# A change to a kernel

A Trainium2 kernel in raw Bass. Each change is traced through the code before it is run; then its result is given, and at the end why.

## The inputs

The reference program's inputs, by name, type and shape:

~~~text
x: float32 [4, 128, 128, 128]
L0_conv_A_kernel: float32 [128, 7, 7]
L0_conv_B_kernel: float32 [128, 7, 7]
L0_conv_gate_A_kernel: float32 [128, 7, 7]
L0_conv_gate_B_kernel: float32 [128, 7, 7]
L0_conv_W_out: float32 [128, 128]
L0_conv_b_out: float32 [128]
L1_conv_wf0: float32 [128, 128]
L1_conv_uf0: float32 [128, 128]
L1_conv_bf0: float32 [128]
L1_conv_wf1: float32 [128, 128]
L1_conv_uf1: float32 [128, 128]
L1_conv_bf1: float32 [128]
L1_conv_wi: float32 [128, 128]
L1_conv_ui: float32 [128, 128]
L1_conv_bi: float32 [128]
L1_conv_wo: float32 [128, 128]
L1_conv_uo: float32 [128, 128]
L1_conv_bo: float32 [128]
L1_conv_wc: float32 [128, 128]
L1_conv_uc: float32 [128, 128]
L1_conv_bc: float32 [128]
~~~

## The kernel

This version passes the check below. Parts that the changes do not touch are left out, as marked.

~~~python
from contextlib import ExitStack
import numpy as np
import concourse.bass as bass
from concourse import mybir
F32 = mybir.dt.float32
F16 = mybir.dt.float16
BF16 = mybir.dt.bfloat16
I32 = mybir.dt.int32
ALU = mybir.AluOpType
ACT = mybir.ActivationFunctionType
P = 128
B, HW, C = 4, 128, 128
T = 8
NT = HW // T
TILES = NT * NT
PH = T * T
K = 7
HALO = K // 2
UP, TP = NT + 2, NT + 1
PLANE = UP * TP
XP = NT * TP + NT
XROW = XP + 1
GC = 4
G = C // GC
GN_EPS = 1e-5
SCAN_EPS = 1e-6
STEPS = 8
PLAIN = 1.0 - 0.5 ** STEPS
SROWS = HW + T - 1
DIAGS = 2 * HW - 1
GATES = ("f0", "f1", "i", "o", "c")
NSIG = 4
NG = len(GATES)
W_EXP = 13
EXPONENT = 0x7F800000
TINY = 2.0 ** -100
CORNER = 2 * K - 1
SLOTS = 4
CONV_RING = 3
STAT_AHEAD = 2
TAP_GROUPS = (3, 5, 7, 9, 11, 13, 15)
W_MAX_GROUP = 17
def hold(engine, sem, value, held):
    engine.wait_ge(sem, value)
    engine.sem_inc(held, 1)
def kept_buffers(nc, ctx):
    def sb(name, shape, dtype=F32):
        return ctx.enter_context(nc.sbuf_tensor(name, shape, dtype))
    return {
        "kernels": sb("kernels", [P, 2, K * K]),
        "tap_sum": sb("tap_sum", [P, 1]),
        "corner_conv": sb("corner_conv", [P, K, K * B]),
        "bias": sb("gate_bias", [P, NG]),
        "ps_scale": sb("ps_scale", [P, 1]),
        "w_split": sb("gate_w_split", [P, 2, 2, NG, P], F16),
        "w_bias": sb("gate_w_bias", [P, NSIG * P], BF16),
    }
def stage1(nc, keep, x_tiles, toeplitz, corner_x, corner_kernels, lstm_w, lstm_b, lstm_b_row, conv_out, stats_out):
    with ExitStack() as ctx:
        def sb(name, shape):
            return ctx.enter_context(nc.sbuf_tensor(name, shape, F32))
        def sem(name):
            return ctx.enter_context(nc.semaphore(name))
        x_in = [sb(f"x_in{s}", [P, GC, B, PLANE]) for s in range(SLOTS)]
        toep = [sb(f"toep{s}", [P, GC, 2, P]) for s in range(SLOTS)]
        gate = [sb(f"gate{s}", [P, B * TILES]) for s in range(2)]
        prod = [sb(f"prod{s}", [P, 2, B * TILES]) for s in range(2)]
        soft = [sb(f"soft{s}", [P, 2 * B * TILES]) for s in range(2)]
        all_ones = sb("all_ones", [P, P])
        bn = sb("bn", [P, B, 6])
        mv = sb("mv", [P, B, 2])
        dev = sb("dev", [P, B])
        ssq = sb("ssq", [P, B])
        var_eps = [sb(f"var_eps{s}", [P, B]) for s in range(2)]
        minus_half = sb("minus_half", [P, B])
        shift_scale = [sb(f"shift_scale{s}", [P, 2, B]) for s in range(SLOTS)]
        corner = sb("corner", [P, CORNER, CORNER * B])
        w = sb("gate_w", [P, 2 * NG * P])
        w_abs = sb("gate_w_abs", [P, 2 * NG * P])
        w_max = sb("w_max", [P, 4])
        w_scale = sb("w_scale", [P, 1])
        bias_row = sb("gate_bias_row", [P, NSIG * P])
        bias_rest = sb("gate_bias_rest", [P, 2, NSIG * P])
        bias_bf = ctx.enter_context(nc.sbuf_tensor("gate_bias_bf", [P, 3, NSIG * P], BF16))
        conv_ps = [ctx.enter_context(nc.psum_tensor(f"conv_ps{r}", [P, B * TILES], F32)) for r in range(CONV_RING)]
        mean_ps = ctx.enter_context(nc.psum_tensor("mean_ps", [P, 512], F32))
        ssq_ps = ctx.enter_context(nc.psum_tensor("ssq_ps", [P, 512], F32))
        x_loaded = [sem(f"x_loaded{s}") for s in range(SLOTS)]
        toep_loaded = [sem(f"toep_loaded{s}") for s in range(SLOTS)]
        conv_stored = [sem(f"conv_stored{s}") for s in range(2)]
        stats_stored = [sem(f"stats_stored{s}") for s in range(SLOTS)]
        ones_set = sem("ones_set")
        half_set = sem("half_set")
        held = sem("held")
        bn_done = sem("bn_done")
        part_mean = sem("part_mean")
        sum_mean = sem("sum_mean")
        dev_step = sem("dev_step")
        part_ssq = sem("part_ssq")
        sum_ssq = sem("sum_ssq")
        var_ready = sem("var_ready")
        rstd_ready = sem("rstd_ready")
        normed = sem("normed")
        conv_done = sem("conv_done")
        gate_done = sem("gate_done")
        prod_done = sem("prod_done")
        abs_done = sem("abs_done")
        exp_done = sem("exp_done")
        log_done = sem("log_done")
        soft_done = sem("soft_done")
        corner_loaded = sem("corner_loaded")
        w_loaded = sem("w_loaded")
        prepared = sem("prepared")
        w_part_max = sem("w_part_max")
        w_all_max = sem("w_all_max")
        block = ctx.enter_context(nc.Block())
        @block.sync
        def _(sp):
            def load(g):
                s = g % SLOTS
                used = GC * B * PLANE
                for half in range(2):
                    skip = half * (TP + 1)
                    src = x_tiles[g].rearrange("p c t -> p (c t)")[:, skip:used]
                    sp.dma_start(x_in[s][half * PH:(half + 1) * PH].rearrange("p c b t -> p (c b t)")[:, 0:used - skip],
                                 src).then_inc(x_loaded[s], 16)
                sp.dma_start(toep[s][:].rearrange("k c r m -> k (c r m)"), toeplitz[g]).then_inc(toep_loaded[s], 16)
            def store(g):
                s = g % SLOTS
                sp.wait_ge(rstd_ready, g + 1)
                sp.dma_start(stats_out[g:g + 1], shift_scale[s][0:1].rearrange("p k b -> p k b")
                             ).then_inc(stats_stored[s], 16)
                sp.wait_ge(soft_done, g + 1)
                sp.dma_start(conv_out[g * 2:g * 2 + 2].rearrange("q p t -> p q t"),
                             soft[g % 2][:].rearrange("p (q t) -> p q t", q=2)).then_inc(conv_stored[g % 2], 16)
            for g in range(2):
                load(g)
            sp.dma_start(corner[:], corner_x).then_inc(corner_loaded, 16)
            sp.dma_start(keep["kernels"][:], corner_kernels).then_inc(corner_loaded, 16)
            for g in range(2, SLOTS):
                load(g)
            sp.dma_start(w[:], lstm_w).then_inc(w_loaded, 16)
            sp.dma_start(keep["bias"][:], lstm_b).then_inc(w_loaded, 16)
            sp.dma_start(bias_row[:], lstm_b_row.partition_broadcast(P)).then_inc(w_loaded, 16)
            for g in range(G):
                if g + SLOTS < G:
                    sp.wait_ge(conv_done, GC * (g + 1))
                    load(g + SLOTS)
                if g >= 1:
                    store(g - 1)
            store(G - 1)
            for s in range(SLOTS):
                sp.wait_ge(stats_stored[s], 16 * (G // SLOTS))
            for s in range(2):
                sp.wait_ge(conv_stored[s], 16 * (G // 2))
        @block.gpsimd
        def _(pool):
            pool.memset(minus_half[:], -0.5).then_inc(half_set, 1)
            pool.wait_ge(half_set, 1)
            for g in range(G):
                s = g % SLOTS
                pool.wait_ge(var_ready, g + 1)
                if g >= SLOTS:
                    pool.wait_ge(stats_stored[s], 16 * (g // SLOTS))
                pool.tensor_tensor(shift_scale[s][:, 1, :], var_eps[g % 2][:], minus_half[:], ALU.pow
                                   ).then_inc(rstd_ready, 1)
                hold(pool, rstd_ready, g + 1, held)
                for b in range(B):
                    xs = x_in[s][:, :, b, 0:XP]
                    op = pool.tensor_scalar(xs, xs, shift_scale[s][:, 0, b:b + 1], shift_scale[s][:, 1, b:b + 1],
                                            ALU.add, ALU.mult)
                op.then_inc(normed, 1)
                if g == W_MAX_GROUP:
                    hold(pool, w_part_max, 1, held)
                    pool.partition_all_reduce(w_max[:, 1:2], w_max[:, 0:1], P, bass.bass_isa.ReduceOp.max
                                              ).then_inc(w_all_max, 1)
        @block.tensor
        def _(pe):
            def sum_of_means(g):
                pe.wait_ge(part_mean, g + 1)
                pe.matmul(mean_ps[:, 0:B], all_ones[:], mv[:, :, 0], start=True, stop=True).then_inc(sum_mean, 1)
            def sum_of_squares(g):
                pe.wait_ge(part_ssq, g + 1)
                pe.matmul(ssq_ps[:, 0:B], all_ones[:], ssq[:], start=True, stop=True).then_inc(sum_ssq, 1)
            def channel(g, c):
                m = g * GC + c
                if m >= CONV_RING:
                    pe.wait_ge(prod_done, m - CONV_RING + 1)
                for bb in range(0, B, 2):
                    for right in range(2):
                        rhs = tiles_of(x_in[g % SLOTS], c, bb, right)
                        mm = pe.matmul(conv_ps[m % CONV_RING][:, bb * TILES:(bb + 2) * TILES],
                                       toep[g % SLOTS][:, c, right, :], rhs, start=(right == 0), stop=(right == 1))
                mm.then_inc(conv_done, 1)
            pe.wait_ge(ones_set, 1)
            for g in range(STAT_AHEAD):
                sum_of_means(g)
                sum_of_squares(g)
            for g in range(G):
                pe.wait_ge(normed, g + 1)
                pe.wait_ge(toep_loaded[g % SLOTS], 16 * (g // SLOTS + 1))
                channel(g, 0)
                channel(g, 1)
                channel(g, 2)
                if g + STAT_AHEAD < G:
                    sum_of_means(g + STAT_AHEAD)
                channel(g, 3)
                if g + STAT_AHEAD < G:
                    sum_of_squares(g + STAT_AHEAD)
        @block.scalar
        def _(act):
            def sigmoid(g, c):
                m = g * GC + c
                main = slice(c % 2 * PH, c % 2 * PH + PH)
                other = slice(PH - c % 2 * PH, P - c % 2 * PH)
                act.wait_ge(conv_done, m + 1)
                act.activation(gate[c // 2][main], conv_ps[m % CONV_RING][other], ACT.Sigmoid).then_inc(gate_done, 1)
            def exp_log(g):
                act.preload_act_table_set("natural_log_exp_and_others")
                act.wait_ge(abs_done, g + 1)
                act.activation(soft[g % 2][:], soft[g % 2][:], ACT.Exp, scale=-1.0).then_inc(exp_done, 1)
                act.wait_ge(exp_done, g + 1)
                act.activation(soft[g % 2][:], soft[g % 2][:], ACT.Ln, bias=1.0).then_inc(log_done, 1)
            act.preload_act_table_set("sigmoid_and_others")
            for g in range(G):
                sigmoid(g, 0)
                sigmoid(g, 1)
                if g:
                    exp_log(g - 1)
                    act.preload_act_table_set("sigmoid_and_others")
                sigmoid(g, 2)
                sigmoid(g, 3)
            exp_log(G - 1)
        @block.vector
        def _(dve):
            def part_means(g):
                s = g % SLOTS
                dve.wait_ge(x_loaded[s], 32 * (g // SLOTS + 1))
                for b in range(B):
                    half = x_in[s][:, :, b, 0:NT * TP].rearrange("p c (u t) -> p c u t", t=TP)
                    op = dve.bn_stats(bn[:, b, :], half[:, :, 0:NT:2, 0:NT])
                op.then_inc(bn_done, 1)
                dve.wait_ge(bn_done, g + 1)
                for b in range(B):
                    op = dve.bn_aggr(mv[:, b, :], bn[:, b, :])
                op.then_inc(part_mean, 1)
            def part_squares(g):
                s = g % SLOTS
                dve.wait_ge(sum_mean, g + 1)
                if g >= SLOTS:
                    dve.wait_ge(normed, g - SLOTS + 1)
                    dve.wait_ge(stats_stored[s], 16 * (g // SLOTS))
                dve.tensor_scalar(shift_scale[s][:, 0, :], mean_ps[:, 0:B], -1.0 / P, None, ALU.mult
                                  ).then_inc(dev_step, 1)
                dve.wait_ge(dev_step, 3 * g + 1)
                dve.tensor_tensor(dev[:], mv[:, :, 0], shift_scale[s][:, 0, :], ALU.add).then_inc(dev_step, 1)
                dve.wait_ge(dev_step, 3 * g + 2)
                dve.tensor_tensor(dev[:], dev[:], dev[:], ALU.mult).then_inc(dev_step, 1)
                dve.wait_ge(dev_step, 3 * g + 3)
                dve.tensor_tensor(ssq[:], dev[:], mv[:, :, 1], ALU.add).then_inc(part_ssq, 1)
            def variance(g):
                dve.wait_ge(sum_ssq, g + 1)
                if g >= 2:
                    dve.wait_ge(rstd_ready, g - 1)
                dve.tensor_scalar(var_eps[g % 2][:], ssq_ps[:, 0:B], 1.0 / P, GN_EPS, ALU.mult, ALU.add
                                  ).then_inc(var_ready, 1)
            def multiply(g, c):
                m = g * GC + c
                main = slice(c % 2 * PH, c % 2 * PH + PH)
                dve.wait_ge(gate_done, m + 1)
                dve.tensor_tensor(prod[g % 2][main, c // 2], conv_ps[m % CONV_RING][main], gate[c // 2][main], ALU.mult
                                  ).then_inc(prod_done, 1)
            def flat(g):
                return prod[g % 2][:].rearrange("p q t -> p (q t)")
            def absolute(g):
                dve.wait_ge(prod_done, GC * (g + 1))
                if g >= 2:
                    dve.wait_ge(conv_stored[g % 2], 16 * (g // 2))
                dve.tensor_scalar(soft[g % 2][:].bitcast(I32), flat(g).bitcast(I32), 0x7FFFFFFF, None,
                                  ALU.bitwise_and).then_inc(abs_done, 1)
            def softplus(g):
                dve.wait_ge(log_done, g + 1)
                dve.scalar_tensor_tensor(out=soft[g % 2][:], in0=flat(g), scalar=0.0, in1=soft[g % 2][:],
                                         op0=ALU.max, op1=ALU.add).then_inc(soft_done, 1)
            chained = [0]
            def chain(op):
                chained[0] += 1
                op.then_inc(prepared, 1)
                dve.wait_ge(prepared, chained[0])
            def corner_taps(p):
                acc = keep["corner_conv"]
                if p == 0:
                    dve.wait_ge(corner_loaded, 32)
                    dve.tensor_reduce(keep["tap_sum"][:], keep["kernels"][:, 1, :], mybir.AxisListType.X, ALU.add)
                for q in range(K):
                    src = corner[:, K - 1 - p:2 * K - 1 - p, (K - 1 - q) * B:(2 * K - 1 - q) * B]
                    tap = keep["kernels"][:, 1, p * K + q:p * K + q + 1]
                    if p == q == 0:
                        chain(dve.tensor_scalar(acc[:], src, tap, None, ALU.mult))
                    else:
                        chain(dve.scalar_tensor_tensor(out=acc[:], in0=src, scalar=tap, in1=acc[:],
                                                       op0=ALU.mult, op1=ALU.add))
            def largest_weights():
                dve.wait_ge(w_loaded, 48)
                chain(dve.tensor_scalar(w_abs[:].bitcast(I32), w[:].bitcast(I32), 0x7FFFFFFF, None, ALU.bitwise_and))
                dve.tensor_reduce(w_max[:, 0:1], w_abs[:], mybir.AxisListType.X, ALU.max).then_inc(w_part_max, 1)
                dve.memset(keep["w_bias"][:], 0.0)
            def weight_scale():
                dve.wait_ge(w_all_max, 1)
                chain(dve.tensor_scalar(w_max[:, 2:3], w_max[:, 1:2], TINY, None, ALU.max))
                chain(dve.tensor_scalar(w_max[:, 3:4].bitcast(I32), w_max[:, 2:3].bitcast(I32), EXPONENT, None,
                                        ALU.bitwise_and))
                chain(dve.reciprocal(w_max[:, 2:3], w_max[:, 3:4]))
                chain(dve.tensor_scalar(w_scale[:], w_max[:, 2:3], 2.0 ** W_EXP, None, ALU.mult))
                chain(dve.tensor_scalar(keep["ps_scale"][:], w_max[:, 3:4], 2.0 ** -W_EXP, None, ALU.mult))
            def split_weights():
                chain(dve.tensor_scalar(w[:], w[:], w_scale[:, 0:1], None, ALU.mult))
                hi, lo = (keep["w_split"][:, q].rearrange("p a g m -> p (a g m)") for q in range(2))
                chain(dve.tensor_copy(hi, w[:]))
                chain(dve.tensor_tensor(lo, w[:], hi, ALU.subtract))
            def split_bias():
                chain(dve.tensor_scalar(bias_row[:], bias_row[:], w_scale[:, 0:1], None, ALU.mult))
                chain(dve.tensor_copy(bias_bf[:, 0], bias_row[:]))
                chain(dve.tensor_tensor(bias_rest[:, 0], bias_row[:], bias_bf[:, 0], ALU.subtract))
                chain(dve.tensor_copy(bias_bf[:, 1], bias_rest[:, 0]))
                chain(dve.tensor_tensor(bias_rest[:, 1], bias_rest[:, 0], bias_bf[:, 1], ALU.subtract))
                chain(dve.tensor_copy(bias_bf[:, 2], bias_rest[:, 1]))
                for q in range(3):
                    row = slice(32 * q, 32 * q + 1)
                    op = dve.tensor_copy(keep["w_bias"][row, :], bias_bf[row, q])
                chain(op)
            def extra(g):
                if g in TAP_GROUPS:
                    corner_taps(TAP_GROUPS.index(g))
                elif g == W_MAX_GROUP:
                    largest_weights()
                elif g == W_MAX_GROUP + 4:
                    weight_scale()
                elif g == W_MAX_GROUP + 5:
                    split_weights()
                elif g == W_MAX_GROUP + 6:
                    split_bias()
            dve.memset(all_ones[:], 1.0).then_inc(ones_set, 1)
            for g in range(STAT_AHEAD):
                part_means(g)
                part_squares(g)
                variance(g)
            for g in range(G):
                multiply(g, 0)
                if g + STAT_AHEAD < G:
                    part_means(g + STAT_AHEAD)
                multiply(g, 1)
                extra(g)
                if g:
                    softplus(g - 1)
                multiply(g, 2)
                if g + STAT_AHEAD < G:
                    part_squares(g + STAT_AHEAD)
                multiply(g, 3)
                absolute(g)
                if g + STAT_AHEAD < G:
                    variance(g + STAT_AHEAD)
            softplus(G - 1)
def tiles_of(x, c, b, right):
    rows = x[:, c, b:b + 2, right * TP:(right + NT) * TP].rearrange("p b (u t) -> p b u t", t=TP)
    return rows[:, :, :, 0:NT]
CHUNK = T // 2
CHUNKS = 2 * T
RING = 4
BANKS = 4
UNITS = CHUNKS * CHUNK // 2
S_LEN = (T - 1) * 2 * HW + T - 1 + HW * HW
def corner_phases(chunk):
    i, half = divmod(chunk, 2)
    if i <= HALO:
        th, row = 0, i + HALO
    elif i >= T - HALO:
        th, row = NT - 1, i - (T - HALO)
    else:
        return None
    if half == 0:
        return th, row, 0, HALO, HALO + 1, 0
    return th, row, 1, 0, HALO, NT - 1
def stage2(nc, keep, ln, conv, stats, x_res, w_out, b_out, group_mean, x2_skewed, x2_last):
    with ExitStack() as ctx:
        def sb(name, shape):
            return ctx.enter_context(nc.sbuf_tensor(name, shape, F32))
        def sem(name):
            return ctx.enter_context(nc.semaphore(name))
        h_in = [sb(f"h_in{s}", [P, CHUNK, TILES]) for s in range(RING)]
        x_in = [sb(f"xr_in{s}", [P, CHUNK * TILES]) for s in range(RING)]
        skewed = [sb("skewed0", [P, S_LEN]), x2_last]
        w_raw = sb("w_raw", [P, P])
        w_plain = sb("w_plain", [P, P])
        eps_col = sb("eps_col", [P, 1])
        b_col = sb("b_col", [P, 1])
        bias = sb("bias2", [P, 1])
        gn = sb("gn", [P, 2, B])
        shift = sb("shift", [P, B])
        zed = sb("zed", [P, K * K * B])
        cc = sb("cc", [P, K * K * B])
        cc4 = sb("cc4", [P, K * K * B])
        factor = sb("factor", [P, K, K, B])
        avg = sb("avg", [P, P])
        bn = sb("bn2", [P, B, UNITS, 6])
        mv = sb("mv2", [P, B, 2])
        dev = sb("dev2", [P, B])
        var_eps = sb("var_eps2", [P, B])
        minus_half = sb("minus_half2", [P, B])
        ps = [ctx.enter_context(nc.psum_tensor(f"y_ps{s}", [P, 2 * TILES], F32)) for s in range(BANKS)]
        small_ps = ctx.enter_context(nc.psum_tensor("small_ps", [P, 512], F32))
        small_loaded = sem("small_loaded")
        gn_loaded = sem("gn_loaded")
        h_loaded = [sem(f"h_loaded{s}") for s in range(RING)]
        x_loaded = [sem(f"xr_loaded{s}") for s in range(RING)]
        stored = [sem(f"skewed_stored{s}") for s in range(2)]
        weights_ready = sem("weights_ready")
        bias_ps = sem("bias_ps")
        prep = sem("prep")
        corner_gate = sem("corner_gate")
        corner_sig = sem("corner_sig")
        corner_a = sem("corner_a")
        factor_ready = sem("factor_ready")
        held = sem("held2")
        patch = sem("patch")
        patched = sem("patched")
        y_done = sem("y_done")
        y_used = sem("y_used")
        folded = sem("folded")
        stat_ps = sem("stat_ps")
        stat_step = sem("stat_step2")
        var_ready = sem("var_ready2")
        ln_ready = sem("ln_ready")
        acc = keep["corner_conv"]
        block = ctx.enter_context(nc.Block())
        GRANT = 2 * RING
        IMAGES = 2
        TURNS = B // IMAGES
        def patches_before(chunk):
            return sum(corner_phases(c) is not None for c in range(chunk))
        PATCHES = patches_before(CHUNKS)
        @block.sync
        def _(sp):
            for q in range(2):
                sp.dma_start(gn[:, q, :], stats[:, q, :].unsqueeze(1).broadcast_to([G, GC, B])
                             ).then_inc(gn_loaded, 16)
            sp.dma_start(w_raw[:], w_out).then_inc(small_loaded, 16)
            sp.dma_start(avg[:], group_mean).then_inc(small_loaded, 16)
            sp.dma_start(b_col[:], b_out).then_inc(small_loaded, 16)
            with sp.Fori(0, TURNS) as turn:
                for image in range(IMAGES):
                    b = turn * IMAGES + image
                    for chunk in range(CHUNKS):
                        s = chunk % RING
                        sp.wait_ge(y_used, (b * CHUNKS + chunk) * 2 + (GRANT - 2 * RING + 2))
                        sp.dma_start(h_in[s][:], conv[:, chunk * CHUNK:(chunk + 1) * CHUNK, bass.ds(b, 1), :]
                                     .rearrange("c j b t -> c (j b) t")).then_inc(h_loaded[s], 16)
                        sp.dma_start(x_in[s][:], x_res[bass.ds(b, 1), :, chunk * CHUNK * TILES:(chunk + 1) * CHUNK * TILES]
                                     .rearrange("b c t -> (b c) t")).then_inc(x_loaded[s], 16)
        @block.tensor
        def _(pe):
            pe.wait_ge(weights_ready, 1)
            pe.matmul(small_ps[:, 0:1], w_plain[:], eps_col[:], start=True, stop=True).then_inc(bias_ps, 1)
            with pe.Fori(0, TURNS) as turn:
                for image in range(IMAGES):
                    for chunk in range(CHUNKS):
                        n = (turn * IMAGES + image) * CHUNKS + chunk
                        if corner_phases(chunk) is None:
                            pe.wait_ge(h_loaded[chunk % RING],
                                       ((turn * IMAGES + image) * (CHUNKS // RING) + chunk // RING + 1) * 16)
                        else:
                            pe.wait_ge(patched, (turn * IMAGES + image) * PATCHES + patches_before(chunk) + 1)
                        for half in range(2):
                            bank = (2 * chunk + half) % BANKS
                            pe.wait_ge(y_used, 2 * n + (half + 1 + GRANT - BANKS))
                            pe.matmul(ps[bank][:], w_plain[:], h_in[chunk % RING][:, 2 * half:2 * half + 2, :],
                                      start=True, stop=True).then_inc(y_done, 1)
            pe.wait_ge(stat_step, 1)
            pe.matmul(small_ps[:, 4:4 + B], avg[:], mv[:, :, 0], start=True, stop=True).then_inc(stat_ps, 1)
            pe.wait_ge(stat_step, 5)
            pe.matmul(small_ps[:, 8:8 + B], avg[:], dev[:], start=True, stop=True).then_inc(stat_ps, 1)
        @block.gpsimd
        def _(pool):
            pool.memset(minus_half[:], -0.5)
            pool.wait_ge(factor_ready, 1)
            with pool.Fori(0, TURNS) as turn:
                for image in range(IMAGES):
                    b = turn * IMAGES + image
                    for chunk in range(CHUNKS):
                        s = chunk % RING
                        phases = corner_phases(chunk)
                        if phases is None:
                            continue
                        hold(pool, h_loaded[s], (b * (CHUNKS // RING) + chunk // RING + 1) * 16, held)
                        th, row, j0, col, count, tw = phases
                        k = 2 * (b * PATCHES + patches_before(chunk))
                        cell = h_in[s][:, j0:j0 + count, (th + tw) % NT * NT + th]
                        fac = factor[:, row, col:col + count, bass.ds(b, 1)].rearrange("p k b -> p (k b)")
                        pool.tensor_scalar(cell, cell, SCAN_EPS, None, ALU.add).then_inc(patch, 1)
                        pool.wait_ge(patch, k + 1)
                        pool.tensor_tensor(cell, cell, fac, ALU.mult).then_inc(patch, 1)
                        hold(pool, patch, k + 2, held)
                        pool.tensor_scalar(cell, cell, SCAN_EPS, None, ALU.subtract).then_inc(patched, 1)
            pool.wait_ge(var_ready, 1)
            pool.tensor_tensor(ln[:, 1, :], var_eps[:], minus_half[:], ALU.pow).then_inc(ln_ready, 1)
            pool.wait_ge(ln_ready, 1)
        @block.scalar
        def _(act):
            act.wait_ge(corner_gate, 1)
            act.activation(zed[:], acc[:].rearrange("p i j -> p (i j)"), ACT.Sigmoid).then_inc(corner_sig, 1)
            act.wait_ge(corner_a, 1)
            a = acc[:].rearrange("p i j -> p (i j)")
            act.activation(zed[:], a, ACT.Sigmoid)
            act.activation(cc[:], a, ACT.Sigmoid, scale=-1.0).then_inc(corner_sig, 1)
            for b in range(B):
                image = b % IMAGES
                act.wait_ge(y_used, GRANT + (b + 1) * UNITS)
                rows = skewed[image][:, 0:(HW + T - 1) * HW].rearrange("p (r t i) -> p r t i", t=NT, i=T)
                for k in range(T - 1):
                    op = act.copy(rows[:, k, :, k + 1:T], rows[:, HW + k, :, k + 1:T])
                op.then_inc(folded, 1)
                act.wait_ge(folded, b + 1)
                if b == B - 1:
                    break
                for q in range(4):
                    r0, r1 = q * HW // 4, (q + 1) * HW // 4
                    act.dma_start(x2_skewed[:, b, r0:r1, :].rearrange("c r i -> c (r i)"),
                                  skewed[image][:, r0 * HW:r1 * HW]).then_inc(stored[image], 16)
            for image, images in enumerate((2, 1)):
                act.wait_ge(stored[image], 16 * 4 * (images + 1))
        @block.vector
        def _(dve):
            steps = [0]
            def chain(op):
                steps[0] += 1
                op.then_inc(prep, 1)
                dve.wait_ge(prep, steps[0])
# ... lines 538 to 564 left out
            chain(dve.tensor_tensor(bias[:], small_ps[:, 0:1], b_col[:], ALU.add))
            def target(image, chunk, half, j):
                i, jj = chunk // 2, chunk % 2 * CHUNK + 2 * half + j
                start = (i + jj) * HW + i
                return skewed[image][:, start:start + HW * HW].rearrange("p (u r t i) -> p u r t i", r=T, t=NT, i=T)
            def bank_stats(b, image, chunk, half):
                src = target(image, chunk, half, 0)[:, :, 0:2, :, 0]
                unit = 2 * chunk + half
                out = bn[:, bass.ds(b, 1), unit, :].rearrange("p b s -> p (b s)")
                dve.bn_stats(out, src)
            with dve.Fori(0, TURNS) as turn:
                for image in range(IMAGES):
                    b = turn * IMAGES + image
                    dve.wait_ge(stored[image], turn * 64 + 64)
                    for chunk in range(CHUNKS):
                        s = chunk % RING
                        dve.wait_ge(x_loaded[s], (b * (CHUNKS // RING) + chunk // RING + 1) * 16)
                        for half in range(2):
                            unit = 2 * chunk + half
                            dve.wait_ge(y_done, b * UNITS + unit + 1)
                            for j in range(2):
                                out = target(image, chunk, half, j)[:, :, 0, :, 0]
                                at = (2 * half + j) * TILES
                                op = dve.scalar_tensor_tensor(
                                    out=out, in0=ps[unit % BANKS][:, j * TILES:(j + 1) * TILES].rearrange(
                                        "p (u t) -> p u t", t=NT),
                                    scalar=bias[:, 0:1],
                                    in1=x_in[s][:, at:at + TILES].rearrange("p (u t) -> p u t", t=NT),
                                    op0=ALU.add, op1=ALU.add)
                            op.then_inc(y_used, 1)
# ... lines 595 to 614 left out
ROWS = 8
X2_SLOTS = 2
NORM_ROW = 3
SPLIT_SLOTS = 4
AHEAD = 3
MERGED = 10
DIRECT = 72
GRID = 1.5 * 2.0 ** 13
BIAS_ROWS = 65
def diagonal(d):
    return max(0, d - (HW - 1)), HW - abs(HW - 1 - d)
def lstm_steps():
    steps, before, last = [], [], {}
    for d in range(DIAGS):
        n = diagonal(d)[1]
        for b0, b1 in [(0, B)] if n <= MERGED else [(0, B // 2), (B // 2, B)]:
            before.append(max(last[b] for b in range(b0, b1)) if d else None)
            steps.append((d, b0, b1))
            for b in range(b0, b1):
                last[b] = len(steps) - 1
    return steps, before
def stage3(nc, prepared, ln, x2_skewed, x2_last, out):
    steps, before = lstm_steps()
    last_step_of = {d: k for k, (d, _, _) in enumerate(steps)}
    blocks = [(d0, min(ROWS, DIAGS - d0)) for d0 in range(0, DIAGS, ROWS)]
    with ExitStack() as ctx:
        def sb(name, shape, dtype=F32):
            return ctx.enter_context(nc.sbuf_tensor(name, shape, dtype))
        def sem(name):
            return ctx.enter_context(nc.semaphore(name))
# ... lines 645 to 659 left out
        ps = [ctx.enter_context(nc.psum_tensor(f"gates_ps{s}", [P, NG + 1, 2 * HW], F32)) for s in range(2)]
# ... lines 661 to 672 left out
        A_STEP, A_SIG, A_CAND, A_TANH = 3, 1, 2, 3
        C_STEP, C_KEPT, C_PAIR, C_CELL = 4, 1, 3, 4
        H_STEP, H_OUT, H_HI, H_LO = 3, 1, 2, 3
        def packed(t, k):
            d, b0, b1 = steps[k]
            cols = (b1 - b0) * diagonal(d)[1]
            if len(t.shape) == 3:
                return t[:, :, 0:cols].rearrange("p g (b n) -> p g b n", b=b1 - b0)
            return t[:, 0:cols].rearrange("p (b n) -> p b n", b=b1 - b0)
        def columns(t, k):
            d, b0, b1 = steps[k]
            return t[:, 0:(b1 - b0) * diagonal(d)[1]]
        def x_row(k):
            d, b0, b1 = steps[k]
            i0, n = diagonal(d)
            return xhat[d // ROWS % 2][:, d % ROWS, b0:b1, i0:i0 + n]
        def x_half(k, half):
            d, b0, b1 = steps[k]
            i0, n = diagonal(d)
            return x_split[:, d % SPLIT_SLOTS, half, b0:b1, i0:i0 + n]
        def summed(k):
            d = steps[k][0] + 1
            return d < DIAGS and not MERGED < diagonal(d)[1] <= DIRECT
        def sums_through(k):
            return sum(summed(q) for q in range(k + 1))
        def alternate(k):
            return k + 1 < len(steps) and before[k + 1] is not None and before[k + 1] < k
        block = ctx.enter_context(nc.Block())
        def span(blk):
            d0, rows = blocks[blk]
            if d0 < HW:
                return 0, d0 + rows
            return d0 - (HW - 1), HW
        @block.sync
        def _(sp):
            def load(blk):
                d0, rows = blocks[blk]
                c0, c1 = span(blk)
                s = blk % X2_SLOTS
                if blk >= X2_SLOTS:
                    sp.wait_ge(out_stored[s], 16 * ROWS * (blk // X2_SLOTS))
                r0 = d0 % HW
                for b in range(B - 1):
                    sp.dma_start(x2[s][:, 0:rows, b, c0:c1], x2_skewed[:, b, r0:r0 + rows, c0:c1]
                                 ).then_inc(x2_loaded[s], 16)
                last = x2_last[:, r0 * HW:(r0 + rows) * HW].rearrange("p (r i) -> p r i", i=HW)
                sp.dma_start(x2[s][:, 0:rows, B - 1, c0:c1], last[:, :, c0:c1]).then_inc(x2_loaded[s], 16)
            load(0)
            load(1)
            for blk, (d0, rows) in enumerate(blocks):
                for d in range(d0, d0 + rows):
                    i0, n = diagonal(d)
                    sp.wait_ge(out_added, last_step_of[d] + 1)
                    with nc.allow_non_contiguous_dma(reason="the first and last diagonals are one cell"):
                        sp.dma_start(out[:, d % HW, :, i0:i0 + n], x2[blk % X2_SLOTS][:, d - d0, :, i0:i0 + n]
                                     ).then_inc(out_stored[blk % X2_SLOTS], 16)
                if blk + X2_SLOTS < len(blocks):
                    load(blk + X2_SLOTS)
            for s in range(X2_SLOTS):
                stores = sum(rows for blk, (_, rows) in enumerate(blocks) if blk % X2_SLOTS == s)
                sp.wait_ge(out_stored[s], 16 * stores)
        @block.gpsimd
        def _(pool):
            def normalise(blk):
                d0, rows = blocks[blk]
                c0, c1 = span(blk)
                pool.wait_ge(x2_loaded[blk % X2_SLOTS], 16 * B * (blk // X2_SLOTS + 1))
                if blk >= 2:
                    pool.wait_ge(x_lo_ready, last_step_of[(blk - 1) * ROWS - 1] + 1)
                for b in range(B):
                    op = pool.tensor_scalar(xhat[blk % 2][:, 0:rows, b, c0:c1], x2[blk % X2_SLOTS][:, 0:rows, b, c0:c1],
                                            ln[:, 0, b:b + 1], ln[:, 1, b:b + 1], ALU.add, ALU.mult)
                op.then_inc(xhat_ready, 1)
            normalise(0)
            for k, (d, b0, b1) in enumerate(steps):
                blk, row = divmod(d, ROWS)
                i0, n = diagonal(d)
                if row == NORM_ROW and b0 == 0 and blk + 1 < len(blocks):
                    normalise(blk + 1)
                x = x2[blk % X2_SLOTS][:, row, b0:b1, i0:i0 + n]
                pool.wait_ge(h_done, H_STEP * k + H_OUT)
                pool.tensor_tensor(x, x, h[d % 2][:, b0:b1, 1 + i0:1 + i0 + n], ALU.add).then_inc(out_added, 1)
        @block.tensor
        def _(pe):
            pe.wait_ge(states_clear, 1)
            for k, (d, b0, b1) in enumerate(steps):
                i0, n = diagonal(d)
                gate_ps = {g: packed(ps[k % 2][:, q, :], k) for q, g in enumerate(GATES)}
                def product(g, part, w_half, rhs, start=False, stop=False):
                    return pe.matmul(gate_ps[g], w_split[:, w_half, part, GATES.index(g), :], rhs,
                                     start=start, stop=stop, skip_group_check=True)
                if k >= 2:
                    pe.wait_ge(act_done, A_STEP * (k - 2) + A_CAND)
                for q, g in enumerate(GATES[:NSIG]):
                    pe.matmul(columns(ps[k % 2][:, q, :], k), w_bias[0:BIAS_ROWS, q * P:(q + 1) * P],
                              columns(ones[0:BIAS_ROWS], k), start=(q % 2 == 0), stop=False, skip_group_check=True)
                pe.wait_ge(x_lo_ready, k + 1)
                x_hi, x_lo = x_half(k, 0), x_half(k, 1)
                for g in GATES:
                    product(g, 0, 0, x_hi, start=(g == "c"))
                    product(g, 0, 0, x_lo)
                    product(g, 0, 1, x_hi)
                prev = h_split[(d + 1) % 2]
                if before[k] is not None:
                    pe.wait_ge(h_done, H_STEP * before[k] + H_HI)
                up, left = ([prev[:, half, b0:b1, i0 + q:i0 + q + n] for half in range(2)] for q in range(2))
                summing = before[k] is not None and summed(before[k])
                cells_of = {"f0": [up], "f1": [left], "i": [up, left], "o": [up, left], "c": [up, left]}
                direct = ("f0", "f1") if summing else ("f0", "f1", "i", "o", "c")
                for g in direct:
                    for hi, _ in cells_of[g]:
                        product(g, 1, 0, hi)
                        product(g, 1, 1, hi)
                if before[k] is not None:
                    pe.wait_ge(h_done, H_STEP * before[k] + H_LO)
                for g in direct:
                    for _, lo in cells_of[g]:
                        done = product(g, 1, 0, lo, stop=(lo is cells_of[g][-1][1]))
                    if g in ("o", "c"):
                        done.then_inc(gates_done, 1)
                if summing:
                    pe.wait_ge(sums_done, sums_through(before[k]))
                    hi, lo = hsum[:, 0, b0:b1, i0:i0 + n], hsum[:, 1, b0:b1, i0:i0 + n]
                    for g in ("i", "o", "c"):
                        product(g, 1, 0, hi)
                        product(g, 1, 1, hi)
                        done = product(g, 1, 0, lo, stop=True)
                        if g != "i":
                            done.then_inc(gates_done, 1)
        @block.scalar
        def _(act):
            def x_high(k):
                act.wait_ge(xhat_ready, steps[k][0] // ROWS + 1)
                act.copy(x_half(k, 0), x_row(k)).then_inc(x_hi_ready, 1)
            act.preload_act_table_set("sigmoid_and_others")
            for k in range(AHEAD):
                x_high(k)
            for k, (d, b0, b1) in enumerate(steps):
                i0, n = diagonal(d)
                s = k % 2
                if k >= 2:
                    act.wait_ge(h_done, H_STEP * (k - 2) + H_OUT)
                act.wait_ge(gates_done, 2 * k + 1)
                cols = (b1 - b0) * n
                act.activation(gates[s][:, :, 0:cols], ps[s][:, 0:NSIG, 0:cols], ACT.Sigmoid,
                               scale=ps_scale[:, 0:1]).then_inc(act_done, 1)
                act.wait_ge(gates_done, 2 * k + 2)
                act.activation(columns(cand[s], k), columns(ps[s][:, NSIG, :], k), ACT.Tanh,
                               bias=bias[:, NSIG:NSIG + 1], scale=ps_scale[:, 0:1]).then_inc(act_done, 1)
                if k + AHEAD < len(steps):
                    x_high(k + AHEAD)
                act.wait_ge(cell_done, C_STEP * k + C_CELL)
                act.activation(packed(tanh_c[s], k), cell[d % 2][:, b0:b1, 1 + i0:1 + i0 + n], ACT.Tanh
                               ).then_inc(act_done, 1)
        @block.vector
        def _(dve):
            def x_low(k):
                dve.wait_ge(x_hi_ready, k + 1)
                dve.tensor_tensor(x_half(k, 1), x_row(k), x_half(k, 0), ALU.subtract).then_inc(x_lo_ready, 1)
            for t in (h[0], h[1], cell[0], cell[1], h_split[0], h_split[1], hsum):
                dve.memset(t[:], 0.0)
            dve.memset(ones[:], 1.0).then_inc(states_clear, 1)
            for k in range(AHEAD):
                x_low(k)
            def kept_parts(k):
                d, b0, b1 = steps[k]
                i0, n = diagonal(d)
                dve.wait_ge(act_done, A_STEP * k + A_SIG)
                up = cell[(d + 1) % 2][:, b0:b1, i0:i0 + n]
                up_left = bass.AP(up.tensor, up.offset, [up.ap[0], [1, 2], *up.ap[1:]])
                dve.tensor_tensor(packed(kept[k % 2], k), packed(gates[k % 2][:, 0:2], k), up_left, ALU.mult
                                  ).then_inc(cell_done, 1)
            def kept_sums(k):
                dve.wait_ge(cell_done, C_STEP * k + C_KEPT)
                dve.tensor_tensor(columns(kept_sum[k % 2], k), columns(kept[k % 2][:, 0], k),
                                  columns(kept[k % 2][:, 1], k), ALU.add).then_inc(cell_done, 1)
            def new_part(k):
                dve.wait_ge(act_done, A_STEP * k + A_CAND)
                dve.tensor_tensor(columns(new[k % 2], k), columns(gates[k % 2][:, 2], k), columns(cand[k % 2], k),
                                  ALU.mult).then_inc(cell_done, 1)
            def cells(k):
                d, b0, b1 = steps[k]
                i0, n = diagonal(d)
                dve.wait_ge(cell_done, C_STEP * k + C_PAIR)
                dve.tensor_tensor(cell[d % 2][:, b0:b1, 1 + i0:1 + i0 + n], packed(kept_sum[k % 2], k),
                                  packed(new[k % 2], k), ALU.add).then_inc(cell_done, 1)
            def h_and_its_high(k):
                d, b0, b1 = steps[k]
                i0, n = diagonal(d)
                here = slice(1 + i0, 1 + i0 + n)
                dve.wait_ge(act_done, A_STEP * k + A_TANH)
                if d >= 2:
                    dve.wait_ge(out_added, last_step_of[d - 2] + 1)
                dve.tensor_tensor(h[d % 2][:, b0:b1, here], packed(gates[k % 2][:, 3], k), packed(tanh_c[k % 2], k),
                                  ALU.mult).then_inc(h_done, 1)
                if d + 1 < DIAGS:
                    dve.wait_ge(h_done, H_STEP * k + H_OUT)
                    dve.tensor_scalar(h_split[d % 2][:, 0, b0:b1, here], h[d % 2][:, b0:b1, here], GRID, GRID,
                                      ALU.add, ALU.subtract).then_inc(h_done, 1)
            def h_low(k):
                d, b0, b1 = steps[k]
                i0, n = diagonal(d)
                here = slice(1 + i0, 1 + i0 + n)
                if d + 1 < DIAGS:
                    dve.wait_ge(h_done, H_STEP * k + H_HI)
                    dve.tensor_tensor(h_split[d % 2][:, 1, b0:b1, here], h[d % 2][:, b0:b1, here],
                                      h_split[d % 2][:, 0, b0:b1, here], ALU.subtract).then_inc(h_done, 1)
            def h_sums(k):
                d, b0, b1 = steps[k]
                if summed(k):
                    j0, m = diagonal(d + 1)
                    split = h_split[d % 2]
                    dve.wait_ge(h_done, H_STEP * k + H_LO)
                    dve.tensor_tensor(hsum[:, :, b0:b1, j0:j0 + m], split[:, :, b0:b1, j0:j0 + m],
                                      split[:, :, b0:b1, 1 + j0:1 + j0 + m], ALU.add).then_inc(sums_done, 1)
            kept_parts(0)
            for k, (d, _, _) in enumerate(steps):
                if diagonal(d)[1] > MERGED:
                    new_part(k)
                    kept_sums(k)
                else:
                    kept_sums(k)
                    new_part(k)
                cells(k)
                if k + AHEAD < len(steps):
                    x_low(k + AHEAD)
                h_and_its_high(k)
                h_low(k)
                if alternate(k):
                    kept_parts(k + 1)
                    h_sums(k)
                else:
                    h_sums(k)
                    if k + 1 < len(steps):
                        kept_parts(k + 1)
def build(nc, out, x_tiles, toeplitz, x_res, corner_x, corner_kernels, w_out, b_out, group_mean, lstm_w, lstm_b, lstm_b_row):
    conv = nc.dram_tensor("conv_scratch", (G * 2, P, B * TILES), F32, kind="Internal").ap()
    stats = nc.dram_tensor("stats_scratch", (G, 2, B), F32, kind="Internal").ap()
    x2_skewed = nc.dram_tensor("x2_scratch", (C, B - 1, HW, HW), F32, kind="Internal").ap()
    with ExitStack() as ctx:
        ln = ctx.enter_context(nc.sbuf_tensor("ln", [P, 2, B], F32))
        kept = kept_buffers(nc, ctx)
        stage1(nc, kept, x_tiles, toeplitz, corner_x, corner_kernels, lstm_w, lstm_b, lstm_b_row, conv, stats)
        x2_last = ctx.enter_context(nc.sbuf_tensor("skewed_last", [P, S_LEN], F32))
        stage2(nc, kept, ln, conv.rearrange("q (h ph) (b t) -> (q h) ph b t", h=2, b=B), stats, x_res,
               w_out, b_out, group_mean, x2_skewed, x2_last)
        stage3(nc, kept, ln, x2_skewed, x2_last, out)
def skew_index():
    u, th = np.meshgrid(np.arange(UP), np.arange(TP), indexing="ij")
    return th % NT, (u - th) % NT
def skewed_tiles(x):
    shifted = np.roll(x, (HALO, HALO), (1, 2)).reshape(B, NT, T, NT, T, C)
    th, tw = skew_index()
    tiles = shifted[:, th, :, tw]
    tiles = tiles.reshape(UP, TP, B, T, T, G, GC).transpose(5, 3, 4, 6, 2, 0, 1)
    return np.ascontiguousarray(tiles.reshape(G, PH, GC * B, PLANE))
def toeplitz_of(main, gate):
    out = np.zeros((C, 2, T, T, 2, 2, T, T), main.dtype)
    for down in range(2):
        for i in range(T):
            for io in range(T):
                p = io + 2 * HALO - (T * down + i)
                if not 0 <= p < K:
                    continue
                for right in range(2):
                    for j in range(T):
                        for jo in range(T):
                            q = jo + 2 * HALO - (T * right + j)
                            if 0 <= q < K:
                                out[0::2, down, i, j, right, 0, io, jo] = main[0::2, p, q]
                                out[0::2, down, i, j, right, 1, io, jo] = gate[0::2, p, q]
                                out[1::2, down, i, j, right, 0, io, jo] = gate[1::2, p, q]
                                out[1::2, down, i, j, right, 1, io, jo] = main[1::2, p, q]
    return np.ascontiguousarray(out.reshape(G, GC, P, 2 * P).swapaxes(1, 2).reshape(G, P, GC * 2 * P))
def skewed_residual(x):
    th, tw = skew_index()
    tiles = x.reshape(B, NT, T, NT, T, C)[:, th[:NT, :NT], :, tw[:NT, :NT]]
    return np.ascontiguousarray(tiles.transpose(2, 5, 3, 4, 0, 1).reshape(B, C, PH * TILES))
def corner_region(x):
    at = np.arange(-2 * HALO, 2 * HALO + 1) % HW
    return np.ascontiguousarray(x[:, at][:, :, at].transpose(3, 1, 2, 0).reshape(C, CORNER, CORNER * B))
def unskew(out):
    i = np.arange(HW)
    r = (i[:, None] + i[None, :]) % HW
    return np.ascontiguousarray(out[:, r, :, i[:, None]].transpose(3, 0, 1, 2))
def kernel(**inputs):
    import concourse.bacc as bacc
    from concourse.bass_utils import run_bass_kernel_spmd
    a = {k: np.asarray(v) for k, v in inputs.items()}
    c0, c1 = "L0_conv_", "L1_conv_"
    arrays = {
        "x_tiles": skewed_tiles(a["x"]),
        "toeplitz": toeplitz_of(a[c0 + "B_kernel"], a[c0 + "gate_B_kernel"]),
        "x_res": skewed_residual(a["x"]),
        "corner_x": corner_region(a["x"]),
        "corner_kernels": np.stack([a[c0 + k].reshape(C, K * K) for k in ("A_kernel", "gate_A_kernel")], 1),
        "w_out": a[c0 + "W_out"],
        "b_out": a[c0 + "b_out"].reshape(C, 1),
        "group_mean": np.kron(np.eye(G, dtype=np.float32), np.full((GC, GC), 1.0 / GC, np.float32)),
        "lstm_w": np.stack([np.stack([a[c1 + k + g] for g in GATES], 1) for k in "wu"], 1).reshape(C, -1),
        "lstm_b": np.stack([a[c1 + "b" + g] for g in GATES], 1),
        "lstm_b_row": np.stack([a[c1 + "b" + g] for g in GATES[:NSIG]]).reshape(-1),
    }
    arrays = {k: np.ascontiguousarray(v) for k, v in arrays.items()}
    nc = bacc.Bacc("TRN2", target_bir_lowering=False, num_devices=1)
    args = {k: nc.dram_tensor(k, v.shape, mybir.dt.from_np(v.dtype), kind="ExternalInput").ap()
            for k, v in arrays.items()}
    out = nc.dram_tensor("out", (C, HW, B, HW), F32, kind="ExternalOutput").ap()
    build(nc, out, **args)
    r = run_bass_kernel_spmd(nc, [arrays], core_ids=[0])
    return unskew(r.results[0]["out"])
~~~

## The check

Each version is built for the chip and then run in the instruction-level simulator with its race detector on. The run must end, and the outputs must be finite and agree with the reference within bounds. A version can fail by a data race, a semaphore race, a deadlock, NaN or inf, wrong values, a read of memory that it has not written, or a refusal by the build. The simulator fills memory that was never written with NaN and refuses most reads of bytes that still belong to an earlier tile. The race detector takes semaphore waits and drains, with what follows from them, as order. Queue order serves between TensorE's matmuls and transposes, except in the row-tile case below; on another engine it does not order a compute instruction's write after an earlier compute instruction's read, whatever the distance. It also counts as data races, when nothing orders them, two engines on one PSUM bank and 32-partition quadrant, reads included; two matmuls from different row tiles of one tiling mode into one bank and quadrant; and two Pool instructions in which different Q7 cores both read or both write the same 16 partitions, the cores being counted from each operand's start partition. A wait on an engine's compute instruction covers its earlier compute instructions. Most reads of SBUF or PSUM bytes last written under another tensor's name are refused, padding included.

## Change 1, to the kernel above

~~~diff
--- before.py
+++ after.py
@@ -61,7 +61,7 @@
             return ctx.enter_context(nc.sbuf_tensor(name, shape, F32))
         def sem(name):
             return ctx.enter_context(nc.semaphore(name))
-        x_in = [sb(f"x_in{s}", [P, GC, B, PLANE]) for s in range(SLOTS)]
+        x_in = [sb(f"x_in{s}", [P, GC, B, XROW]) for s in range(SLOTS)]
         toep = [sb(f"toep{s}", [P, GC, 2, P]) for s in range(SLOTS)]
         gate = [sb(f"gate{s}", [P, B * TILES]) for s in range(2)]
         prod = [sb(f"prod{s}", [P, 2, B * TILES]) for s in range(2)]
@@ -118,12 +118,7 @@
         def _(sp):
             def load(g):
                 s = g % SLOTS
-                used = GC * B * PLANE
-                for half in range(2):
-                    skip = half * (TP + 1)
-                    src = x_tiles[g].rearrange("p c t -> p (c t)")[:, skip:used]
-                    sp.dma_start(x_in[s][half * PH:(half + 1) * PH].rearrange("p c b t -> p (c b t)")[:, 0:used - skip],
-                                 src).then_inc(x_loaded[s], 16)
+                sp.dma_start(x_in[s][:].rearrange("p c b t -> p (c b t)"), x_tiles[g]).then_inc(x_loaded[s], 16)
                 sp.dma_start(toep[s][:].rearrange("k c r m -> k (c r m)"), toeplitz[g]).then_inc(toep_loaded[s], 16)
             def store(g):
                 s = g % SLOTS
@@ -235,7 +230,7 @@
         def _(dve):
             def part_means(g):
                 s = g % SLOTS
-                dve.wait_ge(x_loaded[s], 32 * (g // SLOTS + 1))
+                dve.wait_ge(x_loaded[s], 16 * (g // SLOTS + 1))
                 for b in range(B):
                     half = x_in[s][:, :, b, 0:NT * TP].rearrange("p c (u t) -> p c u t", t=TP)
                     op = dve.bn_stats(bn[:, b, :], half[:, :, 0:NT:2, 0:NT])
@@ -268,6 +263,8 @@
                 m = g * GC + c
                 main = slice(c % 2 * PH, c % 2 * PH + PH)
                 dve.wait_ge(gate_done, m + 1)
+                if c == 0 and g >= 2:
+                    dve.wait_ge(soft_done, g - 1)
                 dve.tensor_tensor(prod[g % 2][main, c // 2], conv_ps[m % CONV_RING][main], gate[c // 2][main], ALU.mult
                                   ).then_inc(prod_done, 1)
             def flat(g):
@@ -351,12 +348,12 @@
                     part_means(g + STAT_AHEAD)
                 multiply(g, 1)
                 extra(g)
+                if g + STAT_AHEAD < G:
+                    part_squares(g + STAT_AHEAD)
+                multiply(g, 2)
+                multiply(g, 3)
                 if g:
                     softplus(g - 1)
-                multiply(g, 2)
-                if g + STAT_AHEAD < G:
-                    part_squares(g + STAT_AHEAD)
-                multiply(g, 3)
                 absolute(g)
                 if g + STAT_AHEAD < G:
                     variance(g + STAT_AHEAD)
@@ -924,8 +921,11 @@
     shifted = np.roll(x, (HALO, HALO), (1, 2)).reshape(B, NT, T, NT, T, C)
     th, tw = skew_index()
     tiles = shifted[:, th, :, tw]
-    tiles = tiles.reshape(UP, TP, B, T, T, G, GC).transpose(5, 3, 4, 6, 2, 0, 1)
-    return np.ascontiguousarray(tiles.reshape(G, PH, GC * B, PLANE))
+    tiles = tiles.reshape(UP, TP, B, T, T, G, GC).transpose(5, 3, 4, 6, 2, 0, 1).reshape(G, PH, GC * B, PLANE)
+    out = np.zeros((G, 2, PH, GC * B, XROW), x.dtype)
+    for half in range(2):
+        out[:, half, :, :, 0:XP] = tiles[..., half * (TP + 1):half * (TP + 1) + XP]
+    return out.reshape(G, P, GC * B * XROW)
 def toeplitz_of(main, gate):
     out = np.zeros((C, 2, T, T, 2, 2, T, T), main.dtype)
     for down in range(2):
~~~

### Trace

1. The diff in order:
 - `x_in` row: `PLANE` to `XROW` (SBUF, four slots).
 - `load(g)`: two half-partition DMAs become one; `x_loaded[s]` rises by 16 per load instead of 32.
 - `part_means`: the `x_loaded` wait becomes 16 per round.
 - `multiply(g, 0)`: new wait on `soft_done` for g >= 2, ahead of a write of `prod[g % 2]`.
 - DVE loop: `part_squares` moves before `multiply(g, 2)`; `softplus(g - 1)` moves after `multiply(g, 3)`.
 - Host `skewed_tiles`: the half shift is done in numpy, giving (G, P, GC\*B\*XROW).

2. Shapes. NT = 16, TP = 17, UP = 18, so PLANE = 306, XP = 272 + 16 = 288, XROW = 289. A slot row falls from 4\*4\*306 = 4896 words to 4\*4\*289 = 4624, so SBUF shrinks. The host returns (32, 128, 4624), and `x_tiles[g]` is [128, 4624]. The destination `rearrange("p c b t -> p (c b t)")` is also [128, 4624]. `kernel` makes the array contiguous and takes the DRAM shape from it. The DMA endpoints agree.

3. Is the data the same? Formerly half 1 was the flat row shifted by TP + 1 = 18, so cell t of a plane held source t + 18. Now `tiles[..., 18:18 + 288]` ends at 306 = PLANE exactly and puts source t + 18 at t. Half 0 takes 0:288. Reshaping (G, 2, PH, ...) to (G, P, ...) puts half 0 on partitions 0-63 and half 1 on 64-127, as before. Cell 288 is zero.

4. Do readers leave a 289-word plane? `tiles_of` with right = 1 slices 17:289, which is 272 words and inside 289. Keeping `0:NT` drops the last word, so the highest cell read is 17 + 15\*17 + 15 = 287. `part_means` slices 0:272, and the Pool normalises 0:288. All cells, the pad included, are written by the DMA under the name `x_in{s}`. The plane stride is 289 on every user, taken from the tensor. In bounds.

5. `x_loaded` counts. Slot 0 takes groups 0, 4, ..., 28. Group 0 brings 16, with wait 16\*(0//4 + 1) = 16; group 4 waits for 32; group 28 for 128. One DMA per slot is in flight, because `load(g + SLOTS)` follows `conv_done >= GC * (g + 1)`. The Trainium skill's DMA page says the full count of 16 means that all data has landed; two DMAs in flight on one semaphore would be the danger to a wait for the count of the first alone, and only one is in flight here. Reload of slot 0 for group 4 waits for conv_done 4. Those matmuls follow `normed` 1, which follows `var_ready` 1 and hence the `bn_stats` reads. No reader of the old bytes remains.

6. Moving `softplus`: can `multiply` overwrite `prod` while `softplus` still reads it? Softplus(g-2) reads prod[g % 2] in trip g-1, now after `multiply(g-1, 3)`, so `absolute(g-1)` waiting on `prod_done` 4g no longer covers it. The new line does: softplus(g-2) is the (g-1)-th increment of `soft_done`, and `dve.wait_ge(soft_done, g - 1)` asks for exactly that. At g = 2: wait 1, supplied by softplus(0) in trip 1. At g = 31: wait 30, supplied by softplus(29) in trip 30. The c = 1, 2, 3 writes follow the same wait on the queue. Absolute(g-2), the other reader, comes before the multiplies of trip g-1, whose `prod_done` was waited for. Closed.

7. Can the new waits form a cycle? Softplus(g-1) in trip g waits for `log_done` g. Scalar runs `exp_log(g - 1)` after sigmoid(g, 1), needing `abs_done` g from the end of trip g-1 and conv_done 4g + 2. Sigmoid(g, 2) follows exp_log and supplies multiply(g, 2). Nothing there needs softplus(g-1). At g = 1, exp_log(0) needs absolute(0), already issued. No cycle.

8. `part_squares(g + 2)` before `multiply(g, 2)`: does its `sum_mean` depend on that multiply? PE issues sum_of_means(g+2) after channel(g, 2). That channel is m = 4g + 2 and waits for `prod_done` 4g, which multiply(g-1, 3) gives. `part_mean` g + 3 comes from part_means(g+2), after multiply(g, 0). At g = 0, channel(0, 2) has no ring wait; at g = 29, `prod_done` 116 comes from trip 28. The moved call also waits for `normed` g - 1 and the statistics store of group g - 2. Sync issues that store in its iteration g - 1, after conv_done 4g and store(g-3), which needs soft_done g - 2 from trip g - 2. All are earlier than trip g's softplus.

9. Does the move expose `dev`, `ssq`, `mv` or the PSUM statistics? Before the new `dev` write, variance(g+1) at the end of trip g-1 waited for `sum_ssq` g + 2, which follows the last DVE op of part_squares(g+1). The PE read of `ssq` for group g + 1 is done by that wait too. `mean_ps` is next written after `part_mean` g + 4, issued after the DVE read of it. `ssq_ps` is next written after `part_ssq` g + 4, behind variance(g+2). These chains hold.

10. `soft` and `conv_ps`. Absolute(g) writes soft[g % 2] after `conv_stored` 16\*(g//2), so for g = 2 after store(0), which itself follows soft_done 1. Softplus(g-1) touches the other parity. Store(g-2) runs at sync iteration g - 1, needing soft_done g - 1, already given in trip g - 1. For `conv_ps`, channel m waits for `prod_done` m - 2, so multiply m - 3 has read the bank. The gate overwrite by sigmoid m follows channel m, hence `prod_done` m - 2, beyond multiply m - 4.

11. Tail. In trip 31 the guards skip `part_squares`, and softplus(30) runs before absolute(31). Then softplus(31) waits for log_done 32, from the final exp_log. Sync's last store waits for soft_done 32, and `conv_stored` reaches 16\*16 per parity. `extra(g)` stays before the moved call, and its chain shares no buffer with it.

12. Weighing. The riskiest new access is the write of `prod[g % 2]` after the late softplus, and `dve.wait_ge(soft_done, g - 1)` closes it. Layout, counts and cycles all closed too. The forecast is a pass.

Verdict before the run: it passes the check (chance of passing: 93 in 100).

### Result

The version passed the check. It also gave the right result on a Trainium2 chip.

## Why change 1 passed

A near version failed with a data race:

~~~text
RaceCondition: Single-core race (core 0)
WRITE(prod0) without proper synchronization with prior op READ(prod0) which is DVE instruction #62, but this WRITE is only synchronized with DVE instructions through #61.
Prior Instruction I-1957 : DVE TensorScalarPtr wait:S[log_done]>=1 out=[dt.float32@soft0_set:[[2048, 128], [1, 2048]]] in=[dt.float32@prod0_set:[[2048, 128], [1, 2048]], 0, dt.float32@soft0_set:[[2048, 128], [1, 2048]]] op0=AluOpType.max reverse0=False op1=AluOpType.add reverse1=False apply_transpose=False is_tensor_scalar_addr=False is_scalar_tensor_tensor=True is_tensor_tensor_scan=False negate_second_output=False  update:S[soft_done]++1
[cut]
~~~

From that version to this one:

~~~diff
--- before.py
+++ after.py
@@ -264,4 +264,6 @@
                 main = slice(c % 2 * PH, c % 2 * PH + PH)
                 dve.wait_ge(gate_done, m + 1)
+                if c == 0 and g >= 2:
+                    dve.wait_ge(soft_done, g - 1)
                 dve.tensor_tensor(prod[g % 2][main, c // 2], conv_ps[m % CONV_RING][main], gate[c // 2][main], ALU.mult
                                   ).then_inc(prod_done, 1)
~~~

The riskiest spot is the reuse of `prod[g % 2]`. With `softplus(g - 1)` moved behind `multiply(g, 3)`, its read of `prod` comes after every multiply that `absolute(g)` waits for, so `prod_done` no longer covers it. In the kernel before the change, `softplus(g - 1)` stood ahead of `multiply(g, 2)`, and the wait `prod_done, GC * (g + 1)` covered that read too.

The line that keeps it right is `dve.wait_ge(soft_done, g - 1)` before `multiply(g, 0)`. `softplus(g - 2)` gives the (g-1)-th increment, so at g = 2 the wait of 1 covers `softplus(0)`.

The near version differs only by that wait. Its message names the prior READ of `prod0` as DVE #62, with `wait:S[log_done]>=1` and `update:S[soft_done]++1`, which is `softplus(0)`. The WRITE of `prod0` is ordered only through #61. The printed part does not show the writing instruction; it is likely `multiply(2, 0)`. The deciding rule is the checker's, as stated and as the message applies it: queue order on this engine does not order a write after an earlier read.

The version passed the check and gave the right result on the chip. The near version on a chip was not run.

The trace in hindsight. Step 6 decided it: it saw that `absolute(g-1)` "waiting on `prod_done` 4g no longer covers it" and matched the wait `g - 1` to `softplus(g - 2)`, at g = 2 and at g = 31. The near version's message confirms the first of these. The recounts hold: 16\*289 = 4624 words a row, highest cell 17 + 255 + 15 = 287, `x_loaded` 128 for group 28, and `prod_done` 116 before channel 118. The pass settles for these runs the doubts of steps 7 and 8 about a cycle and of step 3 about the host layout. No step rested on left-out lines.

To carry over. When a reader of a two-slot buffer is moved later on the Vector queue, check that the next write of that slot is ordered after the reader, for example by a wait on a semaphore the reader itself raises, or on one raised by a later compute instruction of that queue, and count the value on the first reuse.
